# A change to a kernel

A Trainium2 kernel in raw Bass. Each change is traced through the code before it is run; then its result is given, and at the end why.

## The inputs

From the reference program:

~~~python
kernel_name = 'mk_seq_postln_d2_jaxref_r8_4cc7a8'
~~~

The reference program's inputs, by name, type and shape:

~~~text
L0_attn_hidden_states: float32 [1, 2048, 128]
L0_attn_qkv_w: float32 [384, 128]
L0_attn_q_norm_w: float32 [128]
L0_attn_k_norm_w: float32 [128]
L0_attn_lr_proj_w: float32 [12, 128]
L0_attn_lr_proj_b: float32 [12]
L0_attn_w0: float32 [4, 64, 32]
L0_attn_w1: float32 [4, 32, 64]
L0_attn_w2: float32 [4, 64, 32]
L0_ffn_router_w: float32 [8, 128]
L0_ffn_W1: float32 [8, 128, 512]
L0_ffn_b1: float32 [8, 512]
L0_ffn_W2: float32 [8, 512, 128]
L0_ffn_b2: float32 [8, 128]
L1_attn_Wq: float32 [128, 1024]
L1_attn_Wk: float32 [128, 1024]
L1_attn_Wv: float32 [128, 1024]
L1_attn_Wo: float32 [1024, 128]
L1_attn_bo: float32 [128]
L1_ffn_router_DE: float32 [128, 8]
L1_ffn_w1_eDF: float32 [8, 128, 352]
L1_ffn_w3_eDF: float32 [8, 128, 352]
L1_ffn_w2_eFD: float32 [8, 352, 128]
L1_ffn_ws1_DF: float32 [128, 352]
L1_ffn_ws3_DF: float32 [128, 352]
L1_ffn_ws2_FD: float32 [352, 128]
~~~

## The kernel

This version passes the check below. Parts that the changes do not touch are left out, as marked.

~~~python
from contextlib import ExitStack
import numpy as np
import concourse.bass as bass
import concourse.mybir as mybir
F32 = mybir.dt.float32
F32R = mybir.dt.float32r
BF16 = mybir.dt.bfloat16
I32 = mybir.dt.int32
U32 = mybir.dt.uint32
ALU = mybir.AluOpType
ACT = mybir.ActivationFunctionType
AX = mybir.AxisListType
P = 128
# ... lines 14 to 26 left out
    def did(self, instruction):
        instruction.then_inc(self.sem, 1)
        self.n += 1
        return self.n
# ... lines 31 to 35 left out
        self.S = Signals(nc, ctx)
        self.ps = ctx.enter_context(nc.psum_tensor("psum", [P, 8, 512], F32))
        self.dve = Chain(nc.vector, self.S["dve_step"])
        self.pool = Chain(nc.gpsimd, self.S["pool_step"])
    def sb(self, name, shape, dt=F32, ctx=None):
        return (ctx or self.ctx).enter_context(self.nc.sbuf_tensor(name, shape, dt))
# ... lines 42 to 58 left out
    k.before = k.sb("before", [P, P])
# ... lines 60 to 76 left out
    g, pool, S = k.nc.gpsimd, k.pool, k.S
# ... lines 78 to 82 left out
    def keep(t, pattern, base, mult, op=ALU.is_ge, fill=0.0):
        pool.did(g.affine_select(out=t, in_=t, pattern=pattern, compare_op=op, fill=fill, base=base, channel_multiplier=mult))
# ... lines 85 to 99 left out
    a, S = k.nc.scalar, k.S
# ... lines 101 to 108 left out
def allocate_ttt(k, mem):
    t = k.t = Bufs()
    sb = lambda name, shape, dt=F32: k.sb("t_" + name, shape, dt, mem)
# ... lines 112 to 136 left out
        sb(a, [P, 512]) for a in ("sig", "hb", "db", "sg", "hd", "dg", "dh", "v1", "u"))
    t.sigq, t.gq, t.uq, t.hq = (sb(a, [P, 512]) for a in ("sigq", "gq", "uq", "hq"))
    t.X = sb("X", [P, 3, HID])
# ... lines 140 to 145 left out
    t, io, S = k.t, k.io, k.S
# ... lines 147 to 157 left out
def ttt_pe(k):
    t, S, ps, pe = k.t, k.S, k.ps, k.nc.tensor
# ... lines 160 to 233 left out
    for c in range(NC - 1):
# ... lines 235 to 255 left out
        pe.transpose(ps[:, 4, 0:P], t.X[:, 0:2, :].rearrange("p a b -> p (a b)"), k.ident[:, :]).then_inc(S["X_turned"], 1)
        pe.transpose(ps[0:HID, 6, 0:P], t.X[:, 2, :], k.ident[:, :]).then_inc(S["X_turned"], 1)
        for it in range(NI):
# ... lines 259 to 265 left out
            for m in range(3):
                pe.wait_ge(S["G"], at + m + 1)
                if it:
                    pe.wait_ge(S["X"], 12 * c + 3 * (it - 1) + m + 1)
                last = pe.matmul(ps[:, 4 + m, 256:256 + HID], t.Gm[:, m, :], t.X[:, m, :], start=True, stop=True)
                if it < NI - 1:
                    last = pe.matmul(ps[0:HID, 4 + m, 384:512], t.X[:, m, :], t.Gm[:, m, :], start=True, stop=True)
# ... lines 273 to 279 left out
def ttt_act(k):
    t, S, ps, act = k.t, k.S, k.ps, k.nc.scalar
# ... lines 282 to 287 left out
    def weigh(c):
# ... lines 289 to 296 left out
        act.activation(t.vv[:, :, :].rearrange("p a b -> p (a b)"), ps[:, 2, 0:256], ACT.Copy).then_inc(S["v_out"], 1)
# ... lines 298 to 304 left out
    def features(c):
# ... lines 306 to 309 left out
        act.activation(t.qTs[:, :], ps[:, 0, 0:256], ACT.Copy)
        act.activation(t.kTs[:, :], ps[:, 0, 256:512], ACT.Copy)
        act.activation(t.vTs[:, :], ps[:, 2, 256:512], ACT.Copy).then_inc(S["features"], 1)
    def q_products(c):
# ... lines 314 to 317 left out
        act.activation(t.gq[:, :], ps[:, 5, :], ACT.Copy)
        act.activation(t.uq[:, :], ps[:, 6, :], ACT.Copy).then_inc(S["q_out"], 1)
    act.wait_ge(S["w_turned"], 1)
    act.activation(t.wT[:, :], ps[:, 0, 0:384], ACT.Copy)
    act.activation(t.lwT[:, :], ps[:, 0, 384:396], ACT.Copy).then_inc(S["wT"], 1)
# ... lines 323 to 325 left out
    for g in range(4):
        act.wait_ge(S["x_turned"], g + 1)
        act.activation(t.xT[:, g * 512:(g + 1) * 512], ps[:, 4 + g % 3, :], ACT.Copy).then_inc(S["xT"], 1)
# ... lines 329 to 334 left out
    for c in range(NC - 1):
# ... lines 336 to 338 left out
        act.activation(t.hb[:, :], ps[:, 1, :], ACT.Copy).then_inc(S["products_out"], 1)
        act.wait_ge(S["products"], 3 * c + 3)
        act.activation(t.db[:, :], ps[:, 2, :], ACT.Copy).then_inc(S["products_out"], 1)
# ... lines 342 to 348 left out
        act.activation(t.XT[0:HID, 0, :], ps[0:HID, 4, 0:P], ACT.Copy).then_inc(S["XT"], 1)
        act.activation(t.XT[0:HID, 1, :], ps[HID:P, 4, 0:P], ACT.Copy).then_inc(S["XT"], 1)
        act.wait_ge(S["X_turned"], 2 * c + 2)
        act.activation(t.XT[0:HID, 2, :], ps[0:HID, 6, 0:P], ACT.Copy).then_inc(S["XT"], 1)
        for it in range(NI - 1):
            for m in range(3):
                act.wait_ge(S["GX"], 15 * c + 3 * it + m + 1)
                act.activation(t.X[:, m, :], ps[:, 4 + m, 256:256 + HID], ACT.Copy, scale=NS[it][1]).then_inc(S["X"], 1)
                act.activation(t.XT[0:HID, m, :], ps[0:HID, 4 + m, 384:512], ACT.Copy, scale=NS[it][1]).then_inc(S["XT"], 1)
# ... lines 358 to 365 left out
def ttt_dve(k):
    t, S, ps, v, dve = k.t, k.S, k.ps, k.nc.vector, k.dve
# ... lines 368 to 376 left out
    def squares(c):
        v.wait_ge(S["qk_squares"], c + 1)
        v.tensor_reduce(t.ss[:, :], t.sq[:, :, :].rearrange("p a (m d) -> p (a m) d", m=2), AX.X, ALU.add).then_inc(S["row_squares"], 1)
    def roots(c):
        v.wait_ge(S["w_qk_squares"], c + 1)
        v.tensor_reduce(t.s2[:, :], t.sq[:, :, :].rearrange("p a (h d) -> p (a h) d", d=DH), AX.X, ALU.add).then_inc(S["head_squares"], 1)
# ... lines 383 to 417 left out
    v.tensor_reduce(t.rs[:, 0:1], t.sqw[:, 2, :], AX.X, ALU.add).then_inc(S["w_rows"], 1)
# ... lines 419 to 451 left out
    for c in range(NC - 1):
# ... lines 453 to 464 left out
        v.tensor_reduce(t.fn[:, :], t.sqw[:, :, :], AX.X, ALU.add).then_inc(S["grad_rows"], 1)
# ... lines 466 to 470 left out
        v.tensor_tensor(t.X[:, :, :], ps[:, 3, 0:192].rearrange("p (m i) -> p m i", m=3), bcast(t.fn[:, :].unsqueeze(2), [P, 3, HID]),
# ... lines 472 to 491 left out
        v.tensor_reduce(t.rs[:, 0:1], t.sqw[:, 2, :], AX.X, ALU.add).then_inc(S["w_rows"], 1)
        for m, at in ((0, slice(0, HID)), (1, slice(HID, 2 * HID + 1))):
# ... lines 494 to 513 left out
    t, S, g, pool = k.t, k.S, k.nc.gpsimd, k.pool
# ... lines 515 to 555 left out
    S, v, dve = k.S, k.nc.vector, k.dve
    tiles, at = range(g * GROUP, (g + 1) * GROUP), slice(g * GROUP, (g + 1) * GROUP)
# ... lines 558 to 571 left out
    S, act = k.S, k.nc.scalar
    at = slice(g * GROUP, (g + 1) * GROUP)
# ... lines 574 to 576 left out
    S, ps, pe = k.S, k.ps, k.nc.tensor
# ... lines 578 to 592 left out
def transpose_route_act(k, r, xT):
    S, ps, act = k.S, k.ps, k.nc.scalar
    for g in range(4):
        act.wait_ge(S["x_turned"], 4 + 8 * r + g + 1)
        act.activation(xT[:, g * 512:(g + 1) * 512], ps[:, g % 2, :], ACT.Copy).then_inc(S["route_xT"], 1)
def allocate_route(k, b, sb):
    b.mx = sb("mx", [P, NT])
# ... lines 600 to 609 left out
def top_one_dve(k, r, b):
    S, v, dve = k.S, k.nc.vector, k.dve
    logits = k.ps[:, 2, 0:NT * E].rearrange("p (t e) -> p t e", e=E)
    v.wait_ge(S["logits"], 4 * r + 4)
    v.tensor_reduce(b.mx[:, :], logits, AX.X, ALU.max).then_inc(S["top"], 1)
    v.wait_ge(S["top"], r + 1)
    dve.did(v.tensor_tensor(b.cand[:, :, :], logits, bcast(b.mx[:, :].unsqueeze(2), [P, NT, E]), ALU.is_ge))
# ... lines 617 to 619 left out
    dve.did(v.tensor_reduce(b.idx[:, :], b.cand[:, :, :], AX.X, ALU.min))
# ... lines 621 to 625 left out
    S, ps, pe = k.S, k.ps, k.nc.tensor
# ... lines 627 to 631 left out
def dispatch_dve(k, r, b, bank, experts):
    S, ps, v, dve = k.S, k.ps, k.nc.vector, k.dve
# ... lines 634 to 648 left out
    dve.did(v.tensor_reduce(b.nt[:, 0, 1:E + 1], b.cnt[:, :, :], AX.X, ALU.add))
# ... lines 650 to 659 left out
    dve.did(v.tensor_reduce(b.tef[:, :], b.te[:, :, :], AX.X, ALU.add))
# ... lines 661 to 669 left out
    dve.did(v.tensor_reduce(b.sl[:, :], b.pos[:, :, :], AX.X, ALU.add))
# ... lines 671 to 673 left out
    S, g = k.S, k.nc.gpsimd
# ... lines 675 to 679 left out
    S, g = k.S, k.nc.gpsimd
# ... lines 681 to 686 left out
    S, v, dve = k.S, k.nc.vector, k.dve
    for g in range(4):
        at = slice(g * GROUP, (g + 1) * GROUP)
# ... lines 690 to 700 left out
    S, sp = k.S, k.nc.sync
# ... lines 702 to 707 left out
    S, sp = k.S, k.nc.sync
# ... lines 709 to 722 left out
    S, ps, pe = k.S, k.ps, k.nc.tensor
# ... lines 724 to 753 left out
def tiles_act(k, r, b, up, down):
    S, ps, act = k.S, k.ps, k.nc.scalar
    def turn_out(t):
# ... lines 757 to 760 left out
        act.activation(b.yt[:, u, :], ps[:, 6, TILE:2 * TILE], ACT.Copy).then_inc(S["tile_yt"], 1)
# ... lines 762 to 769 left out
    S, ps, v = k.S, k.ps, k.nc.vector
# ... lines 771 to 800 left out
    sb = lambda name, shape, dt=F32: k.sb("r_" + name, shape, dt, mem)
# ... lines 802 to 819 left out
    b, io, S, sp = k.r, k.io, k.S, k.nc.sync
# ... lines 821 to 827 left out
    b, S, ps, pe = k.r, k.S, k.ps, k.nc.tensor
# ... lines 829 to 871 left out
def relu_act(k):
    b, S, ps, act = k.r, k.S, k.ps, k.nc.scalar
# ... lines 874 to 878 left out
    for g in range(4):
        act.wait_ge(S["prob_rows"], g + 1)
        act.activation(b.prow[:, g * 512:(g + 1) * 512], ps[:, 4 + g, :], ACT.Copy).then_inc(S["prob_rows_out"], 1)
    def up(t):
        u = t % 2
        hp = ps[:, 2 * u:2 * u + 2, :].rearrange("p b t -> p (b t)")
        for half, name in enumerate(("tile_half_up", "tile_up")):
            act.wait_ge(S[name], t + 1)
            if half == 0:
# ... lines 888 to 890 left out
            for c in (2 * half, 2 * half + 1):
# ... lines 892 to 900 left out
def relu_dve(k):
    b, S, ps, v, dve = k.r, k.S, k.ps, k.nc.vector, k.dve
# ... lines 903 to 910 left out
    v.tensor_tensor(b.ex[:, :, :], logits, bcast(b.mx[:, :].unsqueeze(2), [P, NT, E]), ALU.subtract).then_inc(S["below_top"], 1)
    v.wait_ge(S["exps"], 1)
    dve.did(v.tensor_reduce(b.pr[:, :], b.ex[:, :, :], AX.X, ALU.add))
# ... lines 914 to 929 left out
    dve.did(v.tensor_reduce(b.rk[:, :], b.rank[:, :, :], AX.X, ALU.add))
# ... lines 931 to 935 left out
    dve.did(v.tensor_reduce(b.rk[:, :], b.hot[:, :, 1:E], AX.X, ALU.add))
# ... lines 937 to 964 left out
QT = 512
GW_LOADS = (1, 4, 5)
def allocate_gated(k, mem):
    b = k.g = Bufs()
    sb = lambda name, shape, dt=F32: k.sb("g_" + name, shape, dt, mem)
# ... lines 970 to 981 left out
    b.sg = sb("sg", [P, FC1, QT])
    b.hh = sb("hh", [P, 2, FC1, QT])
    b.yTs = sb("yTs", [P, 2, QT])
# ... lines 985 to 987 left out
def gated_loads_sp(k):
    b, io, S, sp = k.g, k.io, k.S, k.nc.sync
    w2v = b.w2[:, :].rearrange("p (e c d) -> p e c d", e=E, c=FC1)
    full = (FC1 - 1) * P
    sp.wait_ge(S["pads"], 1)
    for part, dst, src in (
        (0, b.rT[:, :], io["L1_ffn_router_DE"]),
        (1, b.ws13[:, 0, 0:F1], io["L1_ffn_ws1_DF"]), (1, b.ws13[:, 1, 0:F1], io["L1_ffn_ws3_DF"]),
        (1, b.ws2[:, 0:FC1 - 1, :], io["L1_ffn_ws2_FD"][0:full, :].rearrange("(c p) d -> p c d", p=P)),
        (1, b.ws2[0:FL1, FC1 - 1, :], io["L1_ffn_ws2_FD"][full:F1, :]),
        (2, b.w13[:, :, 0, :], io["L1_ffn_w1_eDF"].rearrange("e p f -> p e f")),
        (2, b.w13[:, :, 1, :], io["L1_ffn_w3_eDF"].rearrange("e p f -> p e f")),
        (2, w2v[0:FL1, :, FC1 - 1, :], io["L1_ffn_w2_eFD"][:, full:F1, :].rearrange("e p d -> p e d")),
# ... lines 1001 to 1004 left out
def gated_pe(k):
    b, S, ps, pe = k.g, k.S, k.ps, k.nc.tensor
# ... lines 1007 to 1010 left out
    def shared_up(i):
        at = slice(i * QT, (i + 1) * QT)
# ... lines 1013 to 1064 left out
def gated_act(k):
    b, S, ps, act = k.g, k.S, k.ps, k.nc.scalar
    transpose_route_act(k, 1, b.route_xT)
    act.wait_ge(S["top"], 2)
    act.activation(b.gate[:, :], b.mx[:, :], ACT.Sigmoid).then_inc(S["gates"], 1)
# ... lines 1070 to 1075 left out
    def shared_down(i):
# ... lines 1077 to 1080 left out
        act.activation(b.yTs[:, u, :], ps[:, 6, :], ACT.Copy).then_inc(S["shared_yT"], 1)
# ... lines 1082 to 1093 left out
    def down(t):
# ... lines 1095 to 1098 left out
        act.activation(b.yT[:, u, :], ps[:, 7, 0:TILE], ACT.Copy).then_inc(S["tile_yT"], 1)
# ... lines 1100 to 1102 left out
    b, S, ps, v, dve = k.g, k.S, k.ps, k.nc.vector, k.dve
# ... lines 1104 to 1116 left out
        at = slice(i * GROUP, (i + 1) * GROUP)
# ... lines 1118 to 1158 left out
    b, S, g = k.g, k.S, k.nc.gpsimd
# ... lines 1160 to 1166 left out
    S, sp = k.S, k.nc.sync
# ... lines 1168 to 1172 left out
NU = NT * P // QT
PAIRS = 8
UNITS = PAIRS * NU
# ... lines 1176 to 1179 left out
class Plan:
    def __init__(self):
        self.at, self.uses = {}, [0] * 8
        self.high, self.n_high = {}, 0
        self.pool, self.n_pool, self.low_before, self.n_low = {}, 0, {}, 0
        for g in range(NU):
            self.job(("x", g), g, True)
        for h in range(2):
            self.job(("q", 0, h), 4 + h, True)
        for h in range(2):
            for qt in range(NU):
                self.job(("k", 0, qt, h), (6, 7, 0, 1)[qt], True)
        for m in range(8 * NU):
            self.job(("max", 0, m), (2, 3, 6, 7)[m % 4])
            if m % 8 == 7:
                self.job(("v", 0, m // 8), 4 + m // 8 % 2)
            if m == 20:
                self.job(("row", 0, 0), 0)
        self.job(("row", 0, 1), 1)
        self.gpsimd(("split", 1), 3)
        self.before = list(self.uses)
        for U in range(UNITS):
            p, qt = U // NU, U % NU
            for kc in range(NT):
                self.maxima(U, kc, 0)
                if kc == 14 and U < UNITS - 1:
                    self.job(("row", U + 1, 1), B_P)
                if kc in (0, 2) and U < UNITS - 1:
                    self.job(("q", U + 1, kc // 2), B_P, True, True)
                if kc == 1 and U:
                    self.job(("sum", U - 1), B_M + 1)
                if kc in (3, 7) and p < PAIRS - 1:
                    self.job(("k", p + 1, qt, kc // 4), B_P, True, True)
                if kc == 5 and U:
                    self.job(("out", U - 1), B_P)
                if kc == 9 and p < PAIRS - 1:
                    self.job(("v", p + 1, qt), B_P)
                self.maxima(U, kc, 1)
                if kc == 11 and U < UNITS - 1:
                    self.job(("row", U + 1, 0), B_P)
                self.maxima(U, kc, 2)
                if kc == 12 and qt == NU - 1 and p < PAIRS - 2:
                    self.gpsimd(("split", p + 2), 3)
                if kc:
                    self.gpsimd(("add", NT * U + kc))
        self.job(("sum", UNITS - 1), B_M + 1)
        self.job(("out", UNITS - 1), B_P)
    def maxima(self, U, kc, point):
        m = 3 * (kc - 3) + point
        if U < UNITS - 1 and 0 <= m < 8 * NU:
            self.job(("max", U + 1, m), B_M + m % 2)
    def job(self, key, bank, split=False, pool=False):
        self.uses[bank] += 1
        self.at[key] = bank, self.uses[bank]
        if split:
            self.n_high += 1
            self.high[key] = self.n_high
        if pool:
            self.low_before[key] = self.n_low
            self.gpsimd(key)
            self.n_low = self.n_pool
    def gpsimd(self, key, n=1):
        self.n_pool += n
        self.pool[key] = self.n_pool
    def low_ready(self, key):
        return ("att_pool", self.pool[key]) if key in self.pool else (f"free{self.at[key][0]}", self.at[key][1])
def adds_of(step):
    return 15 * (step // NT) + max(step % NT, 1)
def add_key(step):
    return "add", max(step, step // NT * NT + 1)
def allocate_attention_weights(k):
    k.att_w, k.att_o, k.att_b = k.sb("att_Wqkv", [P, 2, 3, P]), k.sb("att_Wo", [P, 2, P]), k.sb("att_b", [P, 1])
def allocate_attention(k, mem):
    b = k.a = Bufs()
    sb = lambda name, shape, dt=F32: k.sb("a_" + name, shape, dt, mem)
    b.xh, b.xl = (sb(a, [P, NT * P], F32R) for a in ("xh", "xl"))
    b.Wq, b.Wk = (sb(a, [P, 2, 2, 2, 2, D], F32R) for a in ("Wq", "Wk"))
    b.Wv = sb("Wv", [P, 2, 2, P], F32R)
    b.K1, b.K2 = (sb(a, [P, 2, 2, NT * P], F32R) for a in ("K1", "K2"))
    b.M1, b.M2 = (sb(a, [P, 2, 2, QT], F32R) for a in ("M1", "M2"))
    b.Vb = sb("Vb", [P, 2, NT, P])
    b.Pb = sb("Pb", [P, 4, 2 * QT])
    b.acc = sb("acc", [P, 2, 2 * QT])
    b.Or = sb("Or", [P, 2, QT])
    b.On = sb("On", [P, QT])
    b.mx = sb("mx", [P, 2, 4, NU])
    b.nm = sb("nm", [P, 2, 4])
    b.rec = sb("rec", [P, QT])
    b.full = sb("full", [P, QT])
    b.plan = Plan()
def load_qkv(k, p):
    cols = slice(p * P, (p + 1) * P)
    for m, name in enumerate(("L1_attn_Wq", "L1_attn_Wk", "L1_attn_Wv")):
        k.nc.sync.dma_start(k.att_w[:, p % 2, m, :], k.io[name][:, cols]).then_inc(k.S[f"att_w{p % 2}"], 16)
def load_o(k, p):
    k.nc.sync.dma_start(k.att_o[:, p % 2, :], k.io["L1_attn_Wo"][p * P:(p + 1) * P, :]).then_inc(k.S[f"att_wo{p % 2}"], 16)
def attention_loads_sp(k):
    load_qkv(k, 0)
    load_qkv(k, 1)
    load_o(k, 0)
    load_o(k, 1)
def attention_sp(k):
    S, sp, plan = k.S, k.nc.sync, k.a.plan
    for p in range(PAIRS):
        if p < PAIRS - 2:
            if p:
                sp.wait_ge(S["att_pool"], plan.pool["split", p])
            else:
                sp.wait_ge(S["first_split"], 3)
            load_qkv(k, p + 2)
        if 0 < p < PAIRS - 1:
            bank, n = plan.at["out", NU * p - 1]
            sp.wait_ge(S[f"full{bank}"], n)
            load_o(k, p + 1)
def w_split(k, engine, p):
    if p:
        engine.wait_ge(k.S["att_pool"], k.a.plan.pool["split", p])
    else:
        engine.wait_ge(k.S["first_split"], 3)
def project(pe, out, W, x, lhs_is_x=False):
    for n, (a, b) in enumerate(((0, 0), (1, 0), (0, 1))):
        lhs, rhs = (x[a], W[b]) if lhs_is_x else (W[a], x[b])
        last = pe.matmul(out, lhs, rhs, start=(n == 0), stop=(n == 2))
    return last
def attention_pe(k):
    b, S, ps, pe = k.a, k.S, k.ps, k.nc.tensor
    plan = b.plan
    def begin(key):
        bank, n = plan.at[key]
        if n > 1:
            pe.wait_ge(S[f"free{bank}"], n - 1)
        return bank
    def end(last, bank):
        last.then_inc(S[f"full{bank}"], 1)
    def queries(U, h):
        p, qt = U // NU, U % NU
        w_split(k, pe, p)
        bank = begin(("q", U, h))
        end(project(pe, ps[:, bank, :], [b.Wq[:, p % 2, s, h].rearrange("p a d -> p (a d)") for s in range(2)],
                    [x[:, qt * QT:(qt + 1) * QT] for x in (b.xh, b.xl)]), bank)
    def keys(p, qt, h):
        w_split(k, pe, p)
        bank = begin(("k", p, qt, h))
        end(project(pe, ps[:, bank, :], [b.Wk[:, p % 2, s, h].rearrange("p a d -> p (a d)") for s in range(2)],
                    [x[:, qt * QT:(qt + 1) * QT] for x in (b.xh, b.xl)]), bank)
    def values(p, qt):
        bank = begin(("v", p, qt))
        for i in range(4):
            last = project(pe, ps[:, bank, i * P:(i + 1) * P], [b.Wv[:, p % 2, s, :] for s in range(2)],
                           [x[:, (4 * qt + i) * P:(4 * qt + i + 1) * P] for x in (b.xh, b.xl)], True)
        end(last, bank)
    def maximum(U, m):
        p, u = U // NU, U % 2
        h, qc, quarter = m // 16, (m % 16) // 4, m % 4
        name, n = plan.low_ready(("q", U, h))
        pe.wait_ge(S[name], n)
        pe.wait_ge(S["high"], plan.high["k", p, quarter, h])
        bank = begin(("max", U, m))
        end(pe.matmul(ps[:, bank, :], b.M1[:, u, h, qc * P:(qc + 1) * P], b.K1[:, p % 2, h, quarter * QT:(quarter + 1) * QT],
                      start=True, stop=True), bank)
    def maxima(U, kc, point):
        m = 3 * (kc - 3) + point
        if U < UNITS - 1 and 0 <= m < 8 * NU:
            maximum(U + 1, m)
    def row(U, h):
        pe.wait_ge(S["negated"], 2 * U + h + 1)
        bank = begin(("row", U, h))
        for qc in range(4):
            last = pe.matmul(ps[D:D + 1, bank, qc * P:(qc + 1) * P], b.nm[:, h, qc:qc + 1], k.ident[:, :], start=True, stop=True)
        end(last, bank)
    def scores(step):
        U, kc = step // NT, step % NT
# ... lines 1352 to 1355 left out
        if kc == 0:
            for h in range(2):
                bank, n = plan.at["row", U, h]
                pe.wait_ge(S[f"free{bank}"], n)
                name, n = plan.low_ready(("k", p, NU - 1, h))
# ... lines 1361 to 1366 left out
    def weigh(step):
        U, kc = step // NT, step % NT
        p = U // NU
        pe.wait_ge(S["probs"], step + 1)
        if kc == 0:
            bank, n = plan.at["v", p, NU - 1]
            pe.wait_ge(S[f"free{bank}"], n)
            if U:
                pe.wait_ge(S["heads_out"], U)
        for h in range(2):
            last = pe.matmul(ps[h * D:(h + 1) * D, B_O, :], b.Vb[:, p % 2, kc, h * D:(h + 1) * D], b.Pb[:, step % 4, h * QT:(h + 1) * QT],
                             start=(kc == 0), stop=(kc == NT - 1))
        last.then_inc(S["weighted"], 1)
    def sums(U):
        pe.wait_ge(S["added_dve"], 15 * (U + 1))
        pe.wait_ge(S["att_pool"], plan.pool["add", NT * U + NT - 1])
        bank = begin(("sum", U))
        for h in range(2):
            last = pe.matmul(ps[h * D:(h + 1) * D, bank, :], k.ones[:, 0:D], b.acc[:, U % 2, h * QT:(h + 1) * QT], start=True, stop=True)
        end(last, bank)
    def output(U):
# ... lines 1388 to 1390 left out
        bank = begin(("out", U))
        end(pe.matmul(ps[:, bank, :], k.att_o[:, p % 2, :], b.On[:, :], start=True, stop=True), bank)
    for g in range(NU):
        pe.wait_ge(S["normed"], 4 + g + 1)
        pe.wait_ge(S["tile_yt"], SLOTS_T)
        bank = begin(("x", g))
# ... lines 1397 to 1399 left out
    for g in range(NU):
        pe.wait_ge(S[f"free{g}"], 1)
    for h in range(2):
        queries(0, h)
    for h in range(2):
        for qt in range(NU):
            keys(0, qt, h)
    for m in range(8 * NU):
        maximum(0, m)
        if m % 8 == 7:
            values(0, m // 8)
        if m == 20:
            row(0, 0)
    row(0, 1)
    for bank in range(NU + 1):
        pe.wait_ge(S[f"free{bank}"], plan.before[bank])
    pe.wait_ge(S["first_split"], 4)
    scores(0)
    for U in range(UNITS):
        p, qt = U // NU, U % NU
        for kc in range(NT):
            step = NT * U + kc
            maxima(U, kc, 0)
            if kc == 14 and U < UNITS - 1:
                row(U + 1, 1)
            if step + 1 < NT * UNITS:
                scores(step + 1)
            if kc in (0, 2) and U < UNITS - 1:
                queries(U + 1, kc // 2)
            if kc == 1 and U:
                sums(U - 1)
            if kc in (3, 7) and p < PAIRS - 1:
                keys(p + 1, qt, kc // 4)
            if kc == 5 and U:
                output(U - 1)
            if kc == 9 and p < PAIRS - 1:
                values(p + 1, qt)
            maxima(U, kc, 1)
            if kc == 11 and U < UNITS - 1:
                row(U + 1, 0)
            weigh(step)
            maxima(U, kc, 2)
    sums(UNITS - 1)
    output(UNITS - 1)
    for g in range(NU):
        bank, n = plan.at["out", UNITS - NU + g]
        pe.wait_ge(S[f"free{bank}"], n)
        for i in range(GROUP):
            last = pe.transpose(ps[:, g, i * P:(i + 1) * P], k.y_all[:, GROUP * g + i, :], k.ident[:, :])
        last.then_inc(S["x_turned"], 1)
def attention_act(k):
    b, S, ps, act = k.a, k.S, k.ps, k.nc.scalar
    plan = b.plan
    def begin(key):
        bank, n = plan.at[key]
        act.wait_ge(S[f"full{bank}"], n)
        return bank
    def split(p):
        act.wait_ge(S[f"att_w{p % 2}"], 16 * LOADS_Q * (p // 2 + 1))
        for m, W in enumerate((b.Wq, b.Wk, b.Wv)):
            src = k.att_w[:, p % 2, m, :]
            if W is b.Wv:
                last = act.activation(W[:, p % 2, 0, :], src, ACT.Copy)
            else:
                last = act.activation(W[:, p % 2, 0], bcast(src.rearrange("p (h d) -> p h d", h=2).unsqueeze(2), [P, 2, 2, D]), ACT.Copy)
            last.then_inc(S["w_high"], 1)
    def low_source(key, rows, bank):
        if key in plan.pool:
            if plan.low_before[key]:
                act.wait_ge(S["att_pool"], plan.low_before[key])
            act.activation(b.full[rows, :], ps[rows, bank, :], ACT.Copy).then_inc(S[f"free{bank}"], 1)
    def queries(U, h):
        bank, u = begin(("q", U, h)), U % 2
        act.activation(b.M1[:, u, h, :], ps[:, bank, :], ACT.Copy)
        act.activation(b.M2[0:D, u, h, :], ps[0:D, bank, :], ACT.Copy).then_inc(S["high"], 1)
        low_source(("q", U, h), slice(D, P), bank)
    def keys(p, qt, h):
        bank = begin(("k", p, qt, h))
        act.activation(b.K1[:, p % 2, h, qt * QT:(qt + 1) * QT], ps[:, bank, :], ACT.Copy).then_inc(S["high"], 1)
        low_source(("k", p, qt, h), slice(0, D), bank)
    def values(p, qt):
        bank = begin(("v", p, qt))
        act.activation(b.Vb[:, p % 2, 4 * qt:4 * qt + 4, :].rearrange("p a d -> p (a d)"), ps[:, bank, :], ACT.Copy).then_inc(S[f"free{bank}"], 1)
    def row(U, h):
        bank = begin(("row", U, h))
        act.activation(b.M2[D:D + 1, U % 2, h, :], ps[D:D + 1, bank, :], ACT.Copy).then_inc(S[f"free{bank}"], 1)
    def probs(step):
        slot, buf = 2 * (step % 2), step % 4
        act.wait_ge(S["scores"], step + 1)
        if step > 3:
            act.wait_ge(S["weighted"], step - 3)
            act.wait_ge(S["added_dve"], adds_of(step - 4))
            act.wait_ge(S["att_pool"], plan.pool[add_key(step - 4)])
        act.activation(b.Pb[:, buf, :], ps[:, slot:slot + 2, :].rearrange("p a b -> p (a b)"), ACT.Exp, scale=SCALE).then_inc(S["probs"], 1)
    act.wait_ge(S["tile_y0"], 16 * (SLOTS_T // 2))
    act.wait_ge(S["tile_y1"], 16 * (SLOTS_T // 2))
    act.activation(b.K2[D:D + 1, 1], bcast(k.ones[D:D + 1, 0:1].unsqueeze(2), [1, 2, NT * P]), ACT.Copy)
    split(0)
    gather_norm_act(k, 1)
    for g in range(NU):
        bank = begin(("x", g))
        act.activation(b.xh[:, g * QT:(g + 1) * QT], ps[:, bank, :], ACT.Copy).then_inc(S["high"], 1)
    split(1)
    for h in range(2):
        queries(0, h)
    for h in range(2):
        for qt in range(NU):
            keys(0, qt, h)
    for m in range(8 * NU):
        if m % 8 == 7:
            values(0, m // 8)
        if m == 20:
            row(0, 0)
    row(0, 1)
    probs(0)
    for U in range(UNITS):
        p, qt = U // NU, U % NU
        for kc in range(NT):
            step = NT * U + kc
            if kc == 14 and U < UNITS - 1:
                row(U + 1, 1)
            if step + 1 < NT * UNITS:
                probs(step + 1)
            if kc in (0, 2) and U < UNITS - 1:
                queries(U + 1, kc // 2)
            if kc in (3, 7) and p < PAIRS - 1:
                keys(p + 1, qt, kc // 4)
            if kc == 9 and p < PAIRS - 1:
                values(p + 1, qt)
            if kc == 12 and qt == NU - 1 and p < PAIRS - 2:
                split(p + 2)
            if kc == 11 and U < UNITS - 1:
                row(U + 1, 0)
            if kc == NT - 1:
                act.wait_ge(S["weighted"], step + 1)
                if U > 1:
                    act.wait_ge(S["normalised"], U - 1)
                act.activation(b.Or[:, U % 2, :], ps[:, B_O, :], ACT.Copy).then_inc(S["heads_out"], 1)
    for g in range(4):
        norm_act(k, 8 + g, g)
def attention_dve(k):
    b, S, ps, v, dve = k.a, k.S, k.ps, k.nc.vector, k.dve
    plan = b.plan
    def begin(key):
        bank, n = plan.at[key]
        v.wait_ge(S[f"full{bank}"], n)
        return bank
    def low_part(key, out, rows, hi, bank):
        v.wait_ge(S["high"], plan.high[key])
        v.tensor_tensor(out, ps[rows, bank, :], hi.bitcast(F32), ALU.subtract).then_inc(S[f"free{bank}"], 1)
    def maximum(U, m):
        h, qc, quarter = m // 16, (m % 16) // 4, m % 4
        bank = begin(("max", U, m))
        v.tensor_reduce(b.mx[:, h, qc, quarter:quarter + 1], ps[:, bank, :], AX.X, ALU.max).then_inc(S[f"free{bank}"], 1)
    def maxima(U, kc, point):
        m = 3 * (kc - 3) + point
        if U < UNITS - 1 and 0 <= m < 8 * NU:
            maximum(U + 1, m)
    def negate(U, h):
        for m in range(16 * h + 12, 16 * h + 16):
            bank, n = plan.at["max", U, m]
            v.wait_ge(S[f"free{bank}"], n)
        if U:
            bank, n = plan.at["row", U - 1, h]
            v.wait_ge(S[f"full{bank}"], n)
        v.tensor_reduce(b.nm[:, h, :], b.mx[:, h, :, :], AX.X, ALU.max, negate=True).then_inc(S["negated"], 1)
    def reciprocal(U, part):
        bank = begin(("sum", U))
        at = slice(part * P, (part + 1) * P)
        last = v.reciprocal(b.rec[:, at], ps[:, bank, at])
        if part < 3:
            dve.did(last)
        else:
            last.then_inc(S[f"free{bank}"], 1)
    def normalise(U):
        bank, n = plan.at["sum", U]
        v.wait_ge(S[f"free{bank}"], n)
        dve.wait()
        v.wait_ge(S["heads_out"], U + 1)
        v.tensor_tensor(b.On[:, :], b.rec[:, :], b.Or[:, U % 2, :], ALU.mult).then_inc(S["normalised"], 1)
    def output(U):
        qt = U % NU
        bank = begin(("out", U))
        if U >= NU:
            v.wait_ge(S[f"free{bank}"], plan.at["out", U - NU][1])
        yq = k.y_all[:, 4 * qt:4 * qt + 4, :]
        v.tensor_tensor(yq, ps[:, bank, :].rearrange("p (a d) -> p a d", a=4), yq, ALU.add).then_inc(S[f"free{bank}"], 1)
    def add(step):
        U, kc = step // NT, step % NT
        u, at = U % 2, slice(POOL, 2 * QT)
        v.wait_ge(S["probs"], step + 1)
        if kc > 1:
            v.wait_ge(S["added_dve"], adds_of(step - 1))
        before = b.Pb[:, (step - 1) % 4, at] if kc == 1 else b.acc[:, u, at]
# ... lines 1594 to 1599 stand in the diff
        src = k.att_w[:, 0, m, :]
        if W is not b.Wv:
            src = bcast(src.rearrange("p (h d) -> p h d", h=2).unsqueeze(2), [P, 2, 2, D])
        hi, lo = (W[:, 0, 0, :], W[:, 0, 1, :]) if W is b.Wv else (W[:, 0, 0], W[:, 0, 1])
        v.tensor_tensor(lo, src, hi.bitcast(F32), ALU.subtract).then_inc(S["first_split"], 1)
    gather_norm_dve(k, 0, k.y_all, k.x_all, 1)
    v.wait_ge(S["relu_small"], 64)
    v.wait_ge(S["normed"], 8)
    v.tensor_copy(k.y_all[:, :, :], bcast(k.att_b[:, :].unsqueeze(2), [P, NT, P])).then_inc(S["first_split"], 1)
    for g in range(NU):
        v.wait_ge(S["high"], g + 1)
        at = slice(g * QT, (g + 1) * QT)
        v.tensor_tensor(b.xl[:, at], ps[:, g, :], b.xh[:, at].bitcast(F32), ALU.subtract).then_inc(S[f"free{g}"], 1)
    for h in range(2):
        bank = begin(("q", 0, h))
        low_part(("q", 0, h), b.M1[D:P, 0, h, :], slice(D, P), b.M1[D:P, 0, h, :], bank)
    for h in range(2):
        for qt in range(NU):
            at = slice(qt * QT, (qt + 1) * QT)
            bank = begin(("k", 0, qt, h))
            low_part(("k", 0, qt, h), b.K2[0:D, 0, h, at], slice(0, D), b.K1[0:D, 0, h, at], bank)
    for m in range(8 * NU):
        maximum(0, m)
        if m == 20:
            negate(0, 0)
    negate(0, 1)
    for U in range(UNITS):
        for kc in range(NT):
            maxima(U, kc, 0)
            if kc in (1, 2) and U:
                for part in (2 * kc - 2, 2 * kc - 1):
                    reciprocal(U - 1, part)
            if kc == 4 and U:
                normalise(U - 1)
            if kc == 5 and U:
                output(U - 1)
            maxima(U, kc, 1)
            if kc in (9, 13) and U < UNITS - 1:
                negate(U + 1, kc // 13)
            if kc:
                add(NT * U + kc)
            maxima(U, kc, 2)
    for part in range(4):
        reciprocal(UNITS - 1, part)
    normalise(UNITS - 1)
    output(UNITS - 1)
def attention_norm_dve(k):
    S, ps, v, dve = k.S, k.ps, k.nc.vector, k.dve
    for g in range(NU):
        at = slice(GROUP * g, GROUP * g + GROUP)
        v.wait_ge(S["x_turned"], 8 + g + 1)
        dve.did(v.tensor_tensor(k.y_all[:, at, :], ps[:, g, :].rearrange("p (a d) -> p a d", a=GROUP), k.x_all[:, at, :], ALU.add))
        dve.wait()
        norm_dve(k, 8 + g, g)
def attention_pool(k):
    b, S, g = k.a, k.S, k.nc.gpsimd
    plan = b.plan
    def split(p):
        for m, W in enumerate((b.Wq, b.Wk, b.Wv)):
            g.wait_ge(S["w_high"], 3 * p + m + 1)
            n = plan.pool["split", p] - 3 + m
            if n:
                g.wait_ge(S["att_pool"], n)
            src = k.att_w[:, p % 2, m, :]
            if W is not b.Wv:
                src = bcast(src.rearrange("p (h d) -> p h d", h=2).unsqueeze(2), [P, 2, 2, D])
            hi, lo = (W[:, p % 2, 0, :], W[:, p % 2, 1, :]) if W is b.Wv else (W[:, p % 2, 0], W[:, p % 2, 1])
            g.tensor_tensor(lo, src, hi.bitcast(F32), ALU.subtract).then_inc(S["att_pool"], 1)
    def low_part(key, out, rows, hi):
        bank, n = plan.at[key]
        g.wait_ge(S[f"free{bank}"], n)
        g.wait_ge(S["att_pool"], plan.pool[key] - 1)
        g.tensor_tensor(out, b.full[rows, :], hi.bitcast(F32), ALU.subtract).then_inc(S["att_pool"], 1)
    def add(step):
        U, kc = step // NT, step % NT
        u, at = U % 2, slice(0, POOL)
        g.wait_ge(S["probs"], step + 1)
        if kc == 1 and U > 1:
            bank, n = plan.at["sum", U - 2]
            g.wait_ge(S[f"full{bank}"], n)
        g.wait_ge(S["att_pool"], plan.pool["add", step] - 1)
        before = b.Pb[:, (step - 1) % 4, at] if kc == 1 else b.acc[:, u, at]
        g.tensor_tensor(b.acc[:, u, at], before, b.Pb[:, step % 4, at], ALU.add).then_inc(S["att_pool"], 1)
    split(1)
    for U in range(UNITS):
        p, qt = U // NU, U % NU
        for kc in range(NT):
            if kc in (0, 2) and U < UNITS - 1:
                h, u = kc // 2, (U + 1) % 2
                low_part(("q", U + 1, h), b.M1[D:P, u, h, :], slice(D, P), b.M1[D:P, u, h, :])
            if kc in (3, 7) and p < PAIRS - 1:
                h, at = kc // 4, slice(qt * QT, (qt + 1) * QT)
# ... lines 1692 to 1759 left out
~~~

## The check

Each version is built for the chip and then run in the instruction-level simulator with its race detector on. The run must end, and the outputs must be finite and agree with the reference within bounds. A version can fail by a data race, a semaphore race, a deadlock, NaN or inf, wrong values, a read of memory that it has not written, or a refusal by the build. The simulator fills memory that was never written with NaN and refuses most reads of bytes that still belong to an earlier tile.

## Change 1, to the kernel above

~~~diff
--- before.py
+++ after.py
@@ -1594,6 +1594,7 @@
         v.tensor_tensor(b.acc[:, u, at], before, b.Pb[:, step % 4, at], ALU.add).then_inc(S["added_dve"], 1)
     v.wait_ge(S["tile_y0"], 16 * (SLOTS_T // 2))
     v.wait_ge(S["tile_y1"], 16 * (SLOTS_T // 2))
+    v.tensor_tensor_scan(b.rec[:, :], b.full[:, :], b.Or[:, 0, :], -1e30, ALU.max, ALU.max)
     dve.did(v.memset(b.K2[D:D + 1, 0].bitcast(F32), 1.0))
     for m, W in enumerate((b.Wq, b.Wk, b.Wv)):
         v.wait_ge(S["w_high"], m + 1)
~~~

### Trace

1. The diff has one hunk. In `attention_dve`, after the two waits on `tile_y0` and `tile_y1` and before the `memset` of `b.K2[D:D + 1, 0]`, one Vector instruction is added: `v.tensor_tensor_scan(b.rec[:, :], b.full[:, :], b.Or[:, 0, :], -1e30, ALU.max, ALU.max)`. It writes `b.rec` ([P, 512] F32) and reads `b.full` ([P, 512] F32) and `b.Or[:, 0, :]` ([P, 512] F32). It touches no PSUM bank and no semaphore, and has no `then_inc`.

2. Operand legality. All three operands are SBUF, F32, [128, 512], and all start at partition 0, so both SBUF inputs share a quadrant and the hang rule for two inputs in different quadrants does not apply. The initial value is an immediate and both operators are `max`. Shapes agree. No space is added, since `rec`, `full` and `Or` are allocated already in `allocate_attention`. Nothing in this rules the instruction out at build.

3. Who writes `b.full` before this point? The printed writer is `low_source` on ScalarE: `act.activation(b.full[rows, :], ps[rows, bank, :], ACT.Copy)`, run only for `key in plan.pool`. `Plan.job` puts a key in `plan.pool` only with `pool=True`, which is the case for `("q", U + 1, ...)` and `("k", p + 1, ...)` inside the `UNITS` loop. For `("q", 0, h)` and `("k", 0, qt, h)` the flag is False, so `low_source` writes nothing. The first write of `full` is therefore at U = 0, kc = 0, key `("q", 1, 0)`, rows 64 to 127.

4. Is that first write before the scan? ScalarE reaches it only after `probs(0)`, which needs `scores`. PE waits `first_split` >= 4 before `scores(0)`. DVE increments `first_split` three times in the loop over `(b.Wq, b.Wk, b.Wv)` and once at the `tensor_copy` into `k.y_all`; all of these follow the scan in DVE program order. So every write of `full` comes after the scan on every schedule.

5. Who writes `b.Or[:, 0, :]`? Only `act.activation(b.Or[:, U % 2, :], ps[:, B_O, :], ACT.Copy)`, first at kc = NT - 1 of U = 0, later still. `b.rec` is written only by `reciprocal`, from U = 1, kc = 1. None of the three tensors has been written under its own name when the scan runs.

6. Could the bytes hold earlier data? `allocate_attention(k, mem)` places `full` and `Or` in a scoped `mem`, as `allocate_ttt` and `allocate_gated` do with theirs, so the region is likely reused by phases. The waits on `tile_y0` and `tile_y1` immediately before suggest that the gated phase's buffers held this space. Either the bytes were never written (NaN in the simulator), or they still belong to an earlier phase's tensor, which the simulator refuses to have read. Both readings are the same kind of fault. The driver that opens and closes `mem` is left out, so which one occurs is not visible.

7. Does the garbage reach anything? `rec` is fully rewritten in four parts: `at = slice(part * P, (part + 1) * P)` for part 0 to 3 covers columns 0 to 511, before `normalise(0)` reads it. The scan's result is thus dead, and wrong output values would not follow. The fault is in the read itself.

8. Does the write of `rec` race with anything? If `rec` lies over an earlier phase's buffer, the waits on `tile_y0` and `tile_y1` to `16 * (SLOTS_T // 2)` cover the gated tile outputs. ScalarE and DVE both wait on them before writing attention buffers, and `K2` and the weight lows are written under the same protection. Later, `reciprocal` writes `rec` after many DVE instructions and waits: `begin(("sum", 0))` waits on a `full` count whose PE chain passes through `probs` and `first_split` increments issued after the scan. The scan carries no increment, but those later DVE completions follow it.

9. Could a race on the read be met earlier? ScalarE's write of `full` rows 64 to 127 comes after PE's `first_split` >= 4, and that count is made by DVE instructions behind the scan, so the read is ordered before it by the same chain. `Or` is written later yet. At the scan's own time no printed attention instruction writes either operand: ScalarE is in the `K2` row copy, `split(0)` and the norm, and Pool in `split(1)`.

10. Weighing. The certain fact is that both inputs are read before any write under their names, on every schedule. No semaphore changes, so neither deadlock nor semaphore race can arise. A NaN outcome would need the simulator to let the read through, and its value is overwritten anyway. A build refusal has no support in the operands. The forecast is that the simulator stops at the scan with a read of bytes unwritten or still another tile's.

Verdict before the run: it reads memory that it has not written, or goes out of bounds (chance of passing: 4 in 100).

### Result

The version read memory that it had not written, or went out of bounds.

~~~text
RuntimeError: Attempt to read data for sbuf tensor a_full (id: 136) accessed memory that's uninitialized
~~~

## Trying a fix

Steps 3 to 6 and 10 found it: the `a_full` (id 136) of the message is `b.full`, the scan's first input; "uninitialized" settles step 6's alternative. `b.Or[:, 0, :]` has the same gap. Both need a completed write before the added scan, placed there since later writers depend on it.

~~~diff
--- before.py
+++ after.py
@@ -1595,4 +1595,7 @@
     v.wait_ge(S["tile_y0"], 16 * (SLOTS_T // 2))
     v.wait_ge(S["tile_y1"], 16 * (SLOTS_T // 2))
+    dve.did(v.memset(b.full[:, :], 0.0))
+    dve.did(v.memset(b.Or[:, 0, :], 0.0))
+    dve.wait()
     v.tensor_tensor_scan(b.rec[:, :], b.full[:, :], b.Or[:, 0, :], -1e30, ALU.max, ALU.max)
     dve.did(v.memset(b.K2[D:D + 1, 0].bitcast(F32), 1.0))
~~~

Both inputs are written whole and `dve.wait()` orders the scan behind the two memsets. ScalarE's later writes of `full` and `Or` still follow `first_split`, hence the memsets and scan. Two extra steps enter the `dve_step` chain, whose count `did` keeps. The remaining risk is the left-out memory layout: the memsets and `rec` may lie over a buffer still in use, though the `tile_y0` and `tile_y1` waits likely cover that. A pass is likely. Chance of passing: 86 in 100.

The patched version passed the check.

The run confirms that no unwritten read remains; the patched version was not run on a chip. The patch cures the fault: the memsets define both inputs and the scan stays. It gives up nothing of the change, though the scan now yields only zeros, which `reciprocal` overwrites. The forecast guesses at left-out lines for the memory layout and for what `dve.wait()` waits on. The `b.Or` memset was not tested alone.

## Why change 1 failed

The deciding rule is the check's: bytes that were never written may not be read by a Vector instruction such as this scan, whether or not the result is used. Before the change each printed reader waited for its writer. Pool's `low_part` waits on `free{bank}`, which `low_source` increments as it fills `full`; `normalise` waits on `heads_out`, which the copy into `Or` increments.

On a chip the stray value would be dead: `reciprocal` rewrites all 512 columns of `rec` in four parts before `normalise(0)` reads them. Both SBUF inputs start in one quadrant, so the Skill page's VectorE hang rule does not apply. By the code, only the checker objects (not run).

The trace in hindsight. Steps 3, 4 and 5 hold and decide the case. Step 6 left open whether the bytes were unwritten or another phase's; the run settled that for `full`. It stopped there, so `Or` rests on step 5.

Steps 6 and 8 name the wrong phase: `gated_act` turns its route at `x_turned` counts 13 to 16, after the attention's 9 to 12, so the waits on `tile_y0` and `tile_y1` cover tiles of an earlier phase. The reuse of `mem` rested on left-out lines. The pass of the patched version, which writes `full`, `Or[:, 0, :]` and `rec` at that point, showed no race there.

To carry over. When an added instruction reads buffers that are already allocated, find the writes that fill all the bytes it reads and check that they are ordered before the read, even where the result is overwritten unread.
